# A change to a kernel

A Trainium2 kernel in Tile. Each change is traced through the code before it is run; then its result is given, and at the end why.

## The inputs

From the reference program:

~~~python
kernel_name = 'mk_prb_d1_jaxref_r4_4aa810'
~~~

The reference program's inputs, by name, type and shape:

~~~text
L0_attn_hidden_states: float32 [4, 1024, 512]
L0_attn_Wq: float32 [512, 2048]
L0_attn_bq: float32 [2048]
L0_attn_Wcmp: float32 [512, 1]
L0_attn_bcmp: float32 [1]
L0_attn_Wk: float32 [512, 128]
L0_attn_bk: float32 [128]
L0_attn_Wv: float32 [512, 128]
L0_attn_bv: float32 [128]
L0_attn_Wlk: float32 [512, 2048]
L0_attn_blk: float32 [2048]
L0_attn_Wlv: float32 [512, 2048]
L0_attn_blv: float32 [2048]
L0_attn_qn_w: float32 [128]
L0_attn_kn_w: float32 [128]
L0_attn_Wo: float32 [2048, 512]
L0_attn_bo: float32 [512]
L0_ffn_input2: float32 [512, 512]
L0_ffn_scale: float32 []
L0_ffn_scale1: float32 []
~~~

## The kernel

This version passes the check below.

~~~python
import math
from contextlib import ExitStack
import numpy as np
import concourse.bass as bass
import concourse.tile as tile
from concourse import mybir
from concourse.bass import ds, ts
from concourse.masks import make_identity
from concourse._compat import with_exitstack
F32 = mybir.dt.float32
BF16 = mybir.dt.bfloat16
U32 = mybir.dt.uint32
AF = mybir.ActivationFunctionType
ALU = mybir.AluOpType
AX = mybir.AxisListType
P = 128
D = 128
RATIO = 4
ROPE = 64
HALF = ROPE // 2
BLK = 32
NB = P // BLK
EPS_LN = 1e-5
EPS_RMS = 1e-6
NEG = -1e30
TAKEN = 3e38
TAKEN_FROM = 1e38
FP8_MIN_NORMAL = 2.0**-6
FP8_OVERFLOW = 1.1 * 2.0**119
@with_exitstack
def kernel_body(
    ctx: ExitStack,
    tc: tile.TileContext,
    hidden: bass.AP,
    Wq: bass.AP,
    bq: bass.AP,
    Wcmp: bass.AP,
    bcmp: bass.AP,
    Wk: bass.AP,
    bk: bass.AP,
    Wv: bass.AP,
    bv: bass.AP,
    Wlk: bass.AP,
    blk: bass.AP,
    Wlv: bass.AP,
    blv: bass.AP,
    qn_w: bass.AP,
    kn_w: bass.AP,
    Wo: bass.AP,
    bo: bass.AP,
    input2: bass.AP,
    scale: bass.AP,
    scale1: bass.AP,
    rope: bass.AP,
    rows: bass.AP,
    out: bass.AP,
):
    nc = tc.nc
    B, S, HID = hidden.shape
    NH = Wq.shape[1] // D
    KK = HID // P
    NCH = S // P
    NU = NH // 2
    NE = P // RATIO
    NT = B * NCH
    NN = NT * NU
    assert S // RATIO <= 2 * P and NU == 8 and HID == 512
    const = ctx.enter_context(tc.tile_pool(name="const", bufs=1))
    work = ctx.enter_context(tc.tile_pool(name="work", bufs=2))
    dram = ctx.enter_context(tc.tile_pool(name="dram", bufs=2, space=bass.MemoryType.DRAM))
    psum = ctx.enter_context(tc.tile_pool(name="psum", bufs=2, space=bass.MemoryType.PSUM))
    def blocks(v):
        return v.rearrange("p (b i) -> p b i", i=BLK)
    def scratch(name, shape=(P, 512), dtype=F32):
        return work.tile(list(shape), dtype, tag="scratch", name=name, bufs=2)
    def pp(name):
        return psum.tile([P, 512], F32, tag="pp", name=name, bufs=2)
    ctx.enter_context(tc.manual_schedule())
    x_tiles, angles = {}, {}
    def load_x(t, purpose):
        b, c = divmod(t, NCH)
        xt = work.tile([P, HID], F32, tag="x", name=f"x_{purpose}_{t}")
        nc.sync.dma_start(xt, hidden[b, ts(c, P), :])
        x_tiles[purpose, t] = xt
    def load_angles(t):
        c = t % NCH
        cs = work.tile([P, ROPE], F32, tag="cs", name=f"cs_{t}")
        nc.sync.dma_start(cs, rope[ts(c, P), :])
        cse = work.tile([NE, ROPE], F32, tag="cse", name=f"cse_{t}")
        nc.sync.dma_start(
            cse, rope.rearrange("(n r) f -> n r f", r=RATIO)[ts(c, NE), RATIO - 1, :]
        )
        angles[t] = (cs, cse)
    wqk_sb = [const.tile([P, KK, 512], F32, name=f"wqk_{u}") for u in range(NU)]
    wlv_sb = [const.tile([P, KK, 256], F32, name=f"wlv_{u}") for u in range(NU)]
    wo_sb = [const.tile([P, 2, HID], F32, name=f"wo_{u}") for u in range(NU)]
    def load_wqk(u, engine):
        for i, w in enumerate((Wq, Wlk)):
            engine.dma_start(
                wqk_sb[u][:, :, ts(i, 256)], w[:, ts(u, 256)].rearrange("(k p) n -> p k n", p=P)
            )
    def load_wlv(u, engine):
        engine.dma_start(wlv_sb[u], Wlv[:, ts(u, 256)].rearrange("(k p) n -> p k n", p=P))
    def load_wo(u, engine):
        engine.dma_start(wo_sb[u], Wo[ts(u, 256), :].rearrange("(h p) n -> p h n", p=P))
    wkv_sb = const.tile([P, KK, 2 * D + 1], F32, name="wkv_sb")
    bias_f = work.tile([P, 1024], F32, tag="probT", name="bias_f", bufs=1)[0:BLK, 0:512]
    bkv_sb = const.tile([NE, 2 * D], F32, name="bkv_sb")
    norm_w = const.tile([P, 2, D], F32, name="norm_w")
    bcmp_sb = const.tile([P, 1], F32, name="bcmp_sb")
    scales = const.tile([P, 2], F32, name="scales")
    blv_n = work.tile([P, 2, P], F32, tag="cT", name="blv_n", bufs=1)[0:NH, 0, :]
    load_x(0, "norm")
    nc.vector.memset(bias_f, 0.0)
    nc.scalar.dma_start(bias_f[0:NU, 0:256], bq.rearrange("(u n) -> u n", u=NU))
    nc.scalar.dma_start(bias_f[0:NU, 256:512], blk.rearrange("(u n) -> u n", u=NU))
    load_wqk(0, nc.sync)
    with nc.allow_non_contiguous_dma(reason="512 words once"):
        nc.scalar.dma_start(
            wkv_sb[:, :, 2 * D : 2 * D + 1], Wcmp.rearrange("(k p) o -> p k o", p=P)
        )
    nc.sync.dma_start(wkv_sb[:, :, 0:D], Wk.rearrange("(k p) n -> p k n", p=P))
    nc.sync.dma_start(wkv_sb[:, :, D : 2 * D], Wv.rearrange("(k p) n -> p k n", p=P))
    nc.scalar.dma_start(norm_w[:, 0, :], qn_w.partition_broadcast(P))
    nc.scalar.dma_start(norm_w[:, 1, :], kn_w.partition_broadcast(P))
    nc.scalar.dma_start(bcmp_sb, bcmp.partition_broadcast(P))
    load_wqk(1, nc.sync)
    load_angles(0)
    nc.scalar.dma_start(bkv_sb[:, 0:D], bk.partition_broadcast(NE))
    nc.scalar.dma_start(bkv_sb[:, D : 2 * D], bv.partition_broadcast(NE))
    load_x(1, "norm")
    load_wqk(2, nc.sync)
    load_wlv(0, nc.sync)
    load_wlv(1, nc.sync)
    load_wlv(2, nc.sync)
    load_angles(1)
    def late_loads():
        nc.scalar.dma_start(blv_n, blv.rearrange("(h d) -> h d", h=NH))
        nc.scalar.dma_start(scales[:, 0:1], scale.partition_broadcast(P))
        nc.scalar.dma_start(scales[:, 1:2], scale1.partition_broadcast(P))
    bias_b = const.tile([P, 512], BF16, name="bias_b")
    nc.vector.memset(bias_b, 0.0)
    nhalf = const.tile([P, 4], F32, name="nhalf")
    nc.vector.memset(nhalf, -0.5)
    logits = const.tile([P, BLK], F32, name="logits")
    nc.vector.memset(logits, 0.0)
    picks = const.tile([P, NE], F32, name="picks")
    ident = const.tile([P, P], F32, name="ident")
    make_identity(nc, ident)
    inv = const.tile([P, 1], F32, name="inv")
    sel = const.tile([P, NU], BF16, name="sel")
    mask_b = const.tile([P, 2 * P + NE], BF16, name="mask_b")
    bo_sb = const.tile([P, HID], F32, name="bo_sb")
    blvT = const.tile([P, NH], F32, name="blvT")
    def small_constants():
        nc.vector.tensor_scalar(
            norm_w[:, 0, :], norm_w[:, 0, :], 1.0 / math.sqrt(D), None, ALU.mult
        )
        part = work.tile([P, 1024], F32, tag="probB", name="part", bufs=1).bitcast(BF16)
        part = part[0:BLK, 0:512]
        nc.vector.tensor_copy(bias_b[0:BLK, :], bias_f)
        nc.vector.tensor_tensor(bias_f, bias_f, bias_b[0:BLK, :], ALU.subtract)
        nc.vector.tensor_copy(part, bias_f)
        nc.vector.tensor_copy(bias_b[BLK : 2 * BLK, :], part)
        nc.vector.tensor_tensor(bias_f, bias_f, part, ALU.subtract)
        nc.vector.tensor_copy(bias_b[2 * BLK : 3 * BLK, :], bias_f)
        nc.vector.tensor_tensor(
            sel, ident[:, 0:NU], ident[:, BLK : BLK + NU], ALU.add
        )
        nc.vector.tensor_tensor(
            sel, sel, ident[:, 2 * BLK : 2 * BLK + NU], ALU.add
        )
    def pick_tokens():
        nc.gpsimd.memset(picks, 1.0)
        for base, step, mult in ((0, -RATIO, 1), (RATIO - 1, RATIO, -1)):
            nc.gpsimd.affine_select(
                out=picks,
                in_=picks,
                compare_op=ALU.is_ge,
                fill=0.0,
                base=base,
                pattern=[[step, NE]],
                channel_multiplier=mult,
            )
    def masks():
        mask_f = scratch("mask_f")
        nc.gpsimd.memset(mask_f[:, 0 : 2 * P + NE], 0.0)
        for cols, step, base, mult in (
            (ds(0, P), 1, 0, -1),
            (ds(P, P), -1, 0, 1),
            (ds(2 * P, NE), -RATIO, 1 - RATIO, 1),
        ):
            n = NE if step == -RATIO else P
            nc.gpsimd.affine_select(
                out=mask_f[:, cols],
                in_=mask_f[:, cols],
                compare_op=ALU.is_ge,
                fill=NEG,
                base=base,
                pattern=[[step, n]],
                channel_multiplier=mult,
            )
        nc.vector.tensor_copy(mask_b, mask_f[:, 0 : 2 * P + NE])
    def late_constants():
        nc.scalar.dma_start(bo_sb, bo.partition_broadcast(P))
        nc.vector.tensor_tensor(inv, scales[:, 0:1], scales[:, 1:2], ALU.mult)
        nc.vector.reciprocal(inv, inv)
        bp = pp("blvT_ps")
        nc.tensor.transpose(bp[:, 0:NH], blv_n, ident[:NH, :NH])
        nc.scalar.activation(blvT, bp[:, 0:NH], AF.Copy, scale=0.5)
    first_row = {}
    def load_first_row(u):
        row = work.tile([P, 1024], F32, tag="probB", name=f"first_row_{u}", bufs=1)[:, 0:512]
        for i, w in enumerate((Wq, Wlk)):
            nc.sync.dma_start(row[:, ts(i, 256)], w[0, ts(u, 256)].partition_broadcast(P))
        first_row[u] = row
    def fold_first_row(u):
        w = wqk_sb[u]
        nc.vector.tensor_tensor(
            w, w, first_row.pop(u).unsqueeze(1).to_broadcast([P, KK, 512]), ALU.subtract
        )
        for i, bias in enumerate((bq, blk)):
            nc.sync.dma_start(
                w[0:1, 0, ts(i, 256)], bias[ts(u, 256)].partition_broadcast(1)
            )
    def quantize(dst, src, scalar, tag, m=None):
        v = scratch(f"qv_{tag}") if tag[0] == "x" else src
        if m is None:
            m = scratch(f"qm_{tag}")
        nc.vector.tensor_scalar(v, src, scalar, None, ALU.mult)
        nc.vector.tensor_scalar(
            m.bitcast(U32), v.bitcast(U32), 0x7F800000, None, ALU.bitwise_and
        )
        nc.vector.tensor_scalar(m, m, FP8_MIN_NORMAL, 1.5 * 2.0**20, ALU.max, ALU.mult)
        nc.gpsimd.tensor_tensor(v, v, m, ALU.add)
        yield
        nc.gpsimd.tensor_tensor(v, v, m, ALU.subtract)
        yield
        nc.gpsimd.tensor_scalar(m, v, FP8_OVERFLOW, 0.0, ALU.mult, ALU.mult)
        yield
        nc.gpsimd.tensor_tensor(dst, v, m, ALU.add)
        yield
    w2_sb = const.tile([P, KK, HID], BF16, name="w2_sb")
    w2_raw = [wo_sb[NU // 2 + k][:, 0, :] for k in range(KK)]
    def round_w2():
        for k in range(KK):
            spare = wo_sb[NU // 2 + k][:, 1, :]
            yield from quantize(w2_sb[:, k, :], w2_raw[k], scales[:, 1:2], f"w2_{k}", spare)
    def rstd_of(ss, n, mul, eps, name):
        r = work.tile([P, 4], F32, tag="rstd", name=name, bufs=4)
        r = r[: ss.shape[0], 0:n]
        nc.gpsimd.tensor_scalar(r, ss, mul, eps, ALU.mult, ALU.add)
        nc.gpsimd.tensor_tensor(r, r, nhalf[: ss.shape[0], 0:n], ALU.pow)
        return r
    def square_sum(acc, src, name):
        junk = work.tile([P, D], BF16, tag="junk", name=f"junk_{name}", bufs=1)
        nc.scalar.activation(junk[: src.shape[0]], src, AF.Square, accum_out=acc)
    def rotate(th, cs, nh, a, name):
        p = th.shape[0]
        a = a.rearrange("p (h t f) -> p h t f", h=nh, t=2)
        bb = work.tile([p, nh, 2, HALF], F32, tag=f"ropeb{nh}", name=f"rb_{name}", bufs=1)
        x12 = th[:, :, 0:ROPE].rearrange("p h (t f) -> p h t f", t=2)
        def wide(v):
            return v.unsqueeze(1).unsqueeze(1).to_broadcast([p, nh, 2, HALF])
        nc.gpsimd.tensor_tensor(bb, x12, wide(cs[:, HALF:ROPE]), ALU.mult)
        yield
        nc.vector.tensor_tensor(a, x12, wide(cs[:, 0:HALF]), ALU.mult)
        yield
        nc.vector.tensor_tensor(x12[:, :, 0, :], a[:, :, 0, :], bb[:, :, 1, :], ALU.subtract)
        nc.vector.tensor_tensor(x12[:, :, 1, :], a[:, :, 1, :], bb[:, :, 0, :], ALU.add)
    entries = {}
    chunks = {}
    def chunk_prep(t):
        b, c = divmod(t, NCH)
        xt = x_tiles.pop(("norm", t))
        if c == 0:
            entries[b] = (
                work.tile([P, 2 * P], F32, tag="ckT", name=f"ckT_{b}"),
                work.tile([P, 2, D], F32, tag="cv", name=f"cv_{b}"),
            )
        ckT, cv = entries[b]
        st = work.tile([P, 8], F32, tag="lnst", name=f"lnst_{t}")
        nc.vector.bn_stats(st[:, 0:6], xt)
        nc.vector.bn_aggr(st[:, 6:8], st[:, 0:6])
        r = rstd_of(st[:, 7:8], 1, 1.0, EPS_LN, f"lnr_{t}")
        yield "A0"
        if c == 0:
            nc.gpsimd.memset(cv, 0.0)
        yield "B0"
        xn = None
        if t:
            off = work.tile([P, 2], F32, tag="off", name=f"off_{t}")
            nc.gpsimd.tensor_scalar(off[:, 0:1], st[:, 6:7], -1.0, None, ALU.mult)
            nc.scalar.activation(
                xt, xt, AF.Identity, bias=off[:, 0:1], scale=1.0, accum_out=off[:, 1:2]
            )
            nc.gpsimd.tensor_scalar(off[:, 1:2], off[:, 1:2], 1.0 / HID, None, ALU.mult)
        else:
            xn = scratch(f"xn_{t}")
            nc.vector.tensor_scalar(xn, xt, st[:, 6:7], r, ALU.subtract, ALU.mult)
        yield "A1"
        if t:
            xn = scratch(f"xn_{t}")
            nc.vector.tensor_scalar(xn, xt, off[:, 1:2], r, ALU.subtract, ALU.mult)
        yield "B1"
        xp = pp(f"xp_{t}")
        for k in range(KK):
            nc.tensor.transpose(xp[:, ts(k, P)], xn[:, ts(k, P)], ident)
        yield "A2"
        xnT = work.tile([P, KK + 1, P], F32, tag="xnT", name=f"xnT_{t}")
        nc.scalar.copy(xnT[:, 0:KK, :].rearrange("p k s -> p (k s)"), xp)
        if t:
            nc.scalar.copy(xnT[:, KK, :], xp[:, 0:P])
            nc.vector.memset(xnT[0:1, KK, :], 1.0)
        chunks[t] = xnT
        yield "B2"
        yp = pp(f"yp_{t}")
        for k in range(KK):
            nc.tensor.matmul(
                yp[:, 0 : 2 * D + 1],
                xnT[:, k, :],
                wkv_sb[:, k, :],
                start=(k == 0),
                stop=(k == KK - 1),
            )
        yield "A3"
        y = scratch(f"y_{t}")[:, 0 : 2 * D + 1]
        nc.scalar.copy(y[:, 0 : 2 * D], yp[:, 0 : 2 * D])
        nc.gpsimd.memset(y[:, 2 * D : 2 * D + 1], 1.0)
        nc.vector.tensor_scalar(
            logits[:, 0:1], yp[:, 2 * D : 2 * D + 1], bcmp_sb, None, ALU.add
        )
        row = work.tile([P, 2, BLK], F32, tag="row", name=f"row_{t}", bufs=1)
        red = work.tile([P, BLK // RATIO], F32, tag="red", name=f"red_{t}", bufs=1)
        nc.vector.transpose(row[:, 0, :], logits)
        fours = row[:, 0, :].rearrange("p (n r) -> p n r", r=RATIO)
        nc.vector.tensor_reduce(red, fours, AX.X, ALU.max)
        nc.vector.tensor_tensor(
            fours, fours, red.unsqueeze(2).to_broadcast([P, BLK // RATIO, RATIO]), ALU.subtract
        )
        nc.scalar.activation(row[:, 0, :], row[:, 0, :], AF.Exp)
        yield "B3"
        yield "A4"
        spread_w = work.tile([P, NE], F32, tag="spread", name=f"spread_{t}", bufs=1)
        nc.vector.transpose(row[:, 1, :], row[:, 0, :])
        nc.vector.tensor_scalar(spread_w, picks, row[:, 1, 0:1], None, ALU.mult)
        yield "B4"
        ep = pp(f"ep_{t}")
        nc.tensor.matmul(ep[0:NE, 0 : 2 * D + 1], spread_w, y, start=True, stop=True)
        yield "A5"
        total = work.tile([NE, 1], F32, tag="total", name=f"total_{t}", bufs=1)
        kv = work.tile([NE, 2, D], F32, tag="kv", name=f"kv_{t}", bufs=1)
        nc.vector.reciprocal(total, ep[0:NE, 2 * D : 2 * D + 1])
        nc.vector.scalar_tensor_tensor(
            kv.rearrange("p h d -> p (h d)"),
            ep[0:NE, 0 : 2 * D],
            total,
            bkv_sb,
            ALU.mult,
            ALU.add,
        )
        yield "B5"
        g, o = divmod(c * NE, P)
        nc.scalar.copy(cv[o : o + NE, g, :], kv[:, 1, :])
        ess = work.tile([NE, 1], F32, tag="ess", name=f"ess_{t}", bufs=1)
        square_sum(ess, kv[:, 0, :], f"e{t}")
        er = rstd_of(ess, 1, 1.0 / D, EPS_RMS, f"er_{t}")
        yield "A6"
        yield "B6"
        ck = kv[:, 0:1, :]
        nc.vector.scalar_tensor_tensor(
            ck[:, 0, :], ck[:, 0, :], er, norm_w[0:NE, 1, :], ALU.mult, ALU.mult
        )
        ra = work.tile([NE, ROPE], F32, tag="ra_e", name=f"ra_e{t}", bufs=1)
        rotation = rotate(ck, angles[t][1], 1, ra, f"e{t}")
        next(rotation)
        next(rotation)
        yield "A7"
        for _ in rotation:
            pass
        yield "B7"
        cp = pp(f"cp_{t}")
        nc.tensor.transpose(cp[:, 0:NE], ck[:, 0, :], ident[:NE, :NE])
        yield "A8"
        nc.scalar.copy(ckT[:, ts(c, NE)], cp[:, 0:NE])
        yield "B8"
    def chunk_eight(t):
        yield
        xt, xnT = x_tiles["sum", t], chunks[t]
        x8 = work.tile([P, KK * P], BF16, tag="x8", name=f"x8_{t}", bufs=1)
        src = xnT[:, 0:KK, :].rearrange("p k s -> p (k s)")
        yield from quantize(x8, src, scales[:, 0:1], f"x_{t}")
        yield
        fp = pp(f"fp_{t}")
        for k in range(KK):
            nc.tensor.matmul(
                fp, x8[:, ts(k, P)], w2_sb[:, k, :], start=(k == 0), stop=(k == KK - 1)
            )
        yield
        f = scratch(f"f_{t}")
        nc.vector.scalar_tensor_tensor(f, fp, inv, bo_sb, ALU.mult, ALU.add)
        nc.gpsimd.tensor_tensor(xt, xt, f, ALU.add)
    units = {}
    def place(n):
        return divmod(n, NU)
    def queries(n):
        t, u = place(n)
        xnT = chunks[t]
        qp = psum.tile([P, 512], F32, tag="qp", name=f"qp_{n}")
        for k in range(KK):
            nc.tensor.matmul(
                qp,
                xnT[:, k if k or not t else KK, :],
                wqk_sb[u][:, k, :],
                start=(k == 0),
                stop=(t > 0 and k == KK - 1),
            )
        if not t:
            nc.tensor.matmul(
                qp, sel[:, u : u + 1].to_broadcast([P, P]), bias_b, start=False, stop=True
            )
        ss = work.tile([P, 4], F32, tag="ss", name=f"ss_{n}")
        units[n] = {"qp": qp, "ss": ss}
    def squares(n, heads):
        w = units[n]
        for i in heads:
            square_sum(w["ss"][:, i : i + 1], w["qp"][:, ts(i, D)], f"{n}_{i}")
    def spread(n):
        w = units[n]
        w["r"] = rstd_of(w["ss"], 4, 1.0 / D, EPS_RMS, f"r_{n}")
    def normalize(n, heads):
        w = units[n]
        qp, r = w["qp"], w["r"]
        if "th" not in w:
            w["th"] = work.tile([P, 4, D], F32, tag="th", name=f"th_{n}", bufs=1)
        th = w["th"]
        for i in heads:
            nc.vector.scalar_tensor_tensor(
                th[:, i, :],
                qp[:, ts(i, D)],
                r[:, i : i + 1],
                norm_w[:, i // 2, :],
                ALU.mult,
                ALU.mult,
            )
    def rotation_of(n):
        w = units[n]
        th = w["th"]
        w.pop("qp")
        thb = work.tile([P, NB, 2, 2 * BLK], F32, tag="thb", name=f"thb_{n}", bufs=1)
        spare = thb.rearrange("p b t x -> p (b t x)")[:, 0 : 4 * ROPE]
        w["rotation"] = rotate(th, angles[place(n)[0]][0], 4, spare, f"{n}")
        next(w["rotation"])
        w["thb"] = thb
    def go_on_rotating(n):
        next(units[n]["rotation"])
    def end_rotation(n):
        for _ in units[n].pop("rotation"):
            pass
    def by_dma(n):
        return NU <= n < NN - 1
    def turn_keys_here(n):
        w = units[n]
        th = w.pop("th")
        w.pop("thb")
        w["tq"] = tq = pp(f"tq_{n}")
        for i in range(4):
            nc.tensor.transpose(tq[:, ts(i, P)], th[:, i, :], ident)
    def keep_keys(n):
        w = units[n]
        tq = w.pop("tq").rearrange("p (t g a i) -> p t g a i", t=2, g=2, a=NB)
        qT, lkT = key_tiles(n)
        nc.scalar.copy(qT.rearrange("p a (i g) -> p g a i", g=2), tq[:, 0])
        nc.scalar.copy(lkT.rearrange("p a (g i) -> p g a i", g=2), tq[:, 1])
    def key_tiles(n):
        w = units[n]
        qT = work.tile([P, NB, 2 * BLK], F32, tag="qT", name=f"qT_{n}", bufs=3)
        lkT = work.tile([P, NB, 2 * BLK], F32, tag="lkT", name=f"lkT_{n}", bufs=NU + 3)
        w["qT"], w["lkT"] = qT.rearrange("p a (i g) -> p (a i) g", g=2), lkT
        return qT, lkT
    def turn_keys(n):
        w = units[n]
        th = w.pop("th").rearrange("p g (b i) -> p b g i", i=BLK)
        thb = w.pop("thb")
        nc.vector.transpose(
            thb[:, :, 0, :].rearrange("p b (i g) -> p b g i", g=2), th[:, :, 0:2, :]
        )
        nc.vector.transpose(
            thb[:, :, 1, :].rearrange("p b (g i) -> p b g i", g=2), th[:, :, 2:4, :]
        )
        turned = dram.tile([NB, NB, BLK, 4 * BLK], F32, tag="qk", name=f"qk_{n}")
        for a in range(NB):
            nc.sync.dma_start(
                turned[a].rearrange("b j x -> j b x"),
                thb[ds(a * BLK, BLK)].rearrange("p b t x -> p b (t x)"),
            )
        w["turned"] = turned
    def fetch_keys(n):
        w = units[n]
        turned = w.pop("turned").rearrange("a b j (t x) -> t (b j) a x", t=2)
        for tile_, of in zip(key_tiles(n), (0, 1)):
            nc.sync.dma_start(tile_, turned[of])
    def values_of(n):
        t, u = place(n)
        xnT = chunks[t]
        vp = pp(f"vp_{n}")
        for k in range(KK):
            nc.tensor.matmul(
                vp[:, 0:256],
                xnT[:, k, :],
                wlv_sb[u][:, k, :],
                start=(k == 0),
                stop=(k == KK - 1),
            )
        units[n]["vp"] = vp
    def keep_values(n):
        w = units[n]
        lv = work.tile([P, 2, D], F32, tag="lv", name=f"lv_{n}", bufs=NU + 2)
        nc.scalar.copy(lv.rearrange("p h d -> p (h d)"), w.pop("vp")[:, 0:256])
        w["lv"] = lv
    probs = [work.tile([P, 512], F32, name=f"prob_{h}", bufs=1) for h in range(2)]
    def columns(n):
        t, _ = place(n)
        c = t % NCH
        lo = 0 if c else P
        m = (c + 1) * NE
        return c, m, ds(lo, 2 * P - lo), ds(2 * P, m)
    def scores(n, h):
        t, _ = place(n)
        c, m, loc, spa = columns(n)
        w = units[n]
        qT, lkT = w["qT"], w["lkT"]
        ckT, _ = entries[t // NCH]
        if not h:
            w["sc"] = psum.tile([P, 2, 512], F32, tag="sc", name=f"sc_{n}", bufs=1)
        sc = w["sc"][:, h, :]
        q = qT[:, :, h]
        if c:
            nc.tensor.matmul(
                blocks(sc[:, 0:P]),
                q,
                units[n - NU]["lkT"][:, :, ds(h * BLK, BLK)],
                start=True,
                stop=True,
            )
        nc.tensor.matmul(
            blocks(sc[:, P : 2 * P]), q, lkT[:, :, ds(h * BLK, BLK)], start=True, stop=True
        )
        nc.tensor.matmul(sc[:, spa], q, ckT[:, 0:m], start=True, stop=True)
    def weigh(n):
        c, m, loc, spa = columns(n)
        w = units[n]
        sc = w.pop("sc")
        top = work.tile([P, 2, 8], F32, tag="top", name=f"top_{n}")
        neg = [
            [
                work.tile([P, 1], F32, tag=f"neg_{h}_{part}", name=f"neg_{h}_{part}_{n}")
                for part in range(2)
            ]
            for h in range(2)
        ]
        tot = work.tile([P, 2, 2], F32, tag="tot", name=f"tot_{n}")
        taken = work.tile([P, 2, 2 * P], BF16, tag="taken", name=f"taken_{n}", bufs=1)
        if n % (NU * NCH) == 0:
            for prob in probs:
                nc.gpsimd.memset(prob[:, 2 * P + NE : 4 * P], 0.0)
        for h in range(2):
            nc.vector.tensor_tensor_reduce(
                sc[:, h, loc],
                sc[:, h, loc],
                mask_b[:, loc],
                -1.0,
                TAKEN,
                ALU.add,
                ALU.min,
                neg[h][0],
            )
        last = sc[:, :, ds(2 * P + m - NE, NE)]
        nc.vector.tensor_tensor(
            last,
            last,
            mask_b[:, 2 * P : 2 * P + NE].unsqueeze(1).to_broadcast([P, 2, NE]),
            ALU.add,
        )
        for h in range(2):
            nc.vector.max(top[:, h, :], sc[:, h, spa])
            nc.vector.tensor_scalar(
                neg[h][1], top[:, h, 0:1], -1.0, 1e29, ALU.mult, ALU.min
            )
            nc.vector.match_replace(taken[:, h, 0:m], top[:, h, :], sc[:, h, spa], TAKEN)
        for h in range(2):
            nc.scalar.activation(
                probs[h][:, loc],
                sc[:, h, loc],
                AF.Exp,
                bias=neg[h][0],
                scale=-1.0,
                accum_out=tot[:, h, 0:1],
            )
            nc.scalar.activation(probs[h][:, spa], sc[:, h, spa], AF.Exp, bias=neg[h][1])
        w.update(tot=tot, taken=taken)
    def settle(n):
        c, m, loc, spa = columns(n)
        w = units[n]
        tot, taken = w["tot"], w.pop("taken")
        for h in range(2):
            nc.vector.scalar_tensor_tensor(
                probs[h][:, spa],
                taken[:, h, 0:m],
                TAKEN_FROM,
                probs[h][:, spa],
                ALU.is_ge,
                ALU.mult,
                accum_out=tot[:, h, 1:2],
            )
        nc.vector.tensor_scalar(tot, tot, 1e-9, None, ALU.max)
        nc.vector.reciprocal(tot, tot)
        for h in range(2):
            nc.vector.tensor_scalar(
                probs[h][:, spa], probs[h][:, spa], tot[:, h, 1:2], None, ALU.mult
            )
    def settle_window(n):
        _, _, loc, _ = columns(n)
        tot = units[n].pop("tot")
        for h in range(2):
            nc.scalar.mul(probs[h][:, loc], probs[h][:, loc], tot[:, h, 0:1])
    def parts_of(n):
        c, m, _, _ = columns(n)
        return range(0 if c else 1, 3 if m <= P else 4)
    def of_heads(tile_, n):
        g = 2 * len(parts_of(n))
        return tile_[:, 0 : NB * g * BLK].rearrange("p (b g i) -> p b g i", g=g, i=BLK)
    def turn(n):
        parts = parts_of(n)
        g = len(parts)
        pb = work.tile([P, 1024], F32, tag="probB", name=f"probB_{n}", bufs=1)
        pb = of_heads(pb, n)
        for h in range(2):
            prob = probs[h]
            nc.vector.transpose(
                pb[:, :, ds(h * g, g), :],
                prob[:, parts[0] * P : (parts[-1] + 1) * P].rearrange(
                    "p (g b i) -> p b g i", b=NB, i=BLK
                ),
            )
        turned = dram.tile([P, 1024], F32, tag="pr", name=f"pr_{n}")
        turned = turned[:, 0 : NB * 2 * g * BLK]
        nc.sync.dma_start(turned, pb.rearrange("p b g i -> p (b g i)"))
        units[n]["pr"] = turned
    def turn_here(n):
        w, parts = units[n], parts_of(n)
        g = len(parts)
        w["tp"] = []
        for h in range(2):
            prob = probs[h]
            if h and g == 2:
                tp = tp[:, g * P :]
            else:
                tp = pp(f"tp_{n}_{h}")
            for i in range(g):
                nc.tensor.transpose(tp[:, ts(i, P)], prob[:, ts(parts[i], P)], ident)
            w["tp"].append(tp[:, 0 : g * P])
    def keep_turned(n):
        w, g = units[n], len(parts_of(n))
        probT = work.tile([P, 1024], F32, tag="probT", name=f"probT_{n}", bufs=1)
        probT = of_heads(probT, n)
        for h, tp in enumerate(w.pop("tp")):
            nc.scalar.copy(
                probT[:, :, ds(h * g, g), :],
                tp.rearrange("p (g a i) -> p a g i", a=NB, i=BLK),
            )
        w["probT"] = probT
    def fetch(n):
        probT = work.tile([P, 1024], F32, tag="probT", name=f"probT_{n}", bufs=1)
        probT = of_heads(probT, n)
        turned = units[n].pop("pr").rearrange("(a j) (b x) -> b j a x", a=NB, b=NB)
        for b in range(NB):
            nc.sync.dma_start(
                probT[ds(b * BLK, BLK)].rearrange("j a g i -> j a (g i)"), turned[b]
            )
        units[n]["probT"] = probT
    def values(n):
        t, _ = place(n)
        _, cv = entries[t // NCH]
        w, parts = units[n], parts_of(n)
        cp = psum.tile([P, 2, P], F32, tag="ctx", name=f"cp_{n}", bufs=1)
        probT = w.pop("probT")
        for h in range(2):
            for i in parts:
                if i < 2:
                    v = (w if i else units[n - NU])["lv"][:, h, :]
                else:
                    v = cv[:, i - 2, :]
                nc.tensor.matmul(
                    blocks(cp[:, h, :]),
                    v,
                    probT[:, :, h * len(parts) + i - parts[0], :],
                    start=(i == parts[0]),
                    stop=(i == parts[-1]),
                )
        w["cp"] = cp
    def keep_context(n):
        _, u = place(n)
        w = units[n]
        cT = work.tile([P, 2, P], F32, tag="cT", name=f"cT_{n}", bufs=1)
        cp = w.pop("cp")
        for h in range(2):
            nc.scalar.activation(
                cT[:, h, :],
                cp[:, h, :],
                AF.Identity,
                bias=blvT[:, 2 * u + h : 2 * u + h + 1],
                scale=0.5,
            )
        w["cT"] = cT
    outs = {}
    def to_output(n):
        t, u = place(n)
        b, c = divmod(t, NCH)
        if u == 0:
            outs[t] = psum.tile([P, HID], F32, tag="out", name=f"op_{t}", bufs=1)
        op, cT = outs[t], units[n].pop("cT")
        for h in range(2):
            nc.tensor.matmul(
                op,
                cT[:, h, :],
                wo_sb[u][:, h, :],
                start=(u == 0 and h == 0),
                stop=(u == NU - 1 and h == 1),
            )
        if u == NU - 1:
            xt = x_tiles.pop(("sum", t))
            nc.vector.tensor_tensor(xt, xt, op, ALU.add)
            nc.sync.dma_start(out[b, ts(c, P), :], xt)
    running = []
    def steps(n=1):
        for g in running:
            for _ in range(n):
                next(g, None)
    def until(g, step):
        for at in g:
            if at == step:
                break
    def for_unit(n, *todo):
        if 0 <= n < NN:
            for f, *more in todo:
                f(n, *more)
    warm = pp("warm")
    for _ in range(12):
        nc.tensor.matmul(warm, bias_b[:, 0:P], bias_b, start=True, stop=True)
    first, rounding = chunk_prep(0), round_w2()
    until(first, "A1")
    until(first, "B2")
    small_constants()
    pick_tokens()
    masks()
    for s in range(-3, NN + 2):
        t, u = place(s)
        if s == -2 or u == 7 and 0 <= t and t + 2 < NT:
            running = [*running[-2:], chunk_prep(t + 2)]
        if u == 3 and 0 <= t < NT:
            load_x(t, "sum")
        if u == 5 and 0 <= t < NT:
            running = [*running[-2:], chunk_eight(t)]
        if u == 4 and 0 <= t and t + 2 < NT:
            load_x(t + 2, "norm")
        for_unit(s, (scores, 0), (scores, 1))
        for_unit(s - 2, (keep_context,))
        for_unit(s, (weigh,))
        if 0 <= s < NU - 1:
            for_unit(s + 1, (turn_keys_here,))
        for_unit(s + 3, (queries,))
        if s < 0:
            for_unit(s + 1, (turn_keys_here,))
            until(first, ("B3", "B6", "B7")[s + 3])
        for_unit(s + 2, (normalize, (0, 1, 2)))
        for_unit(s, (settle,))
        for_unit(s + 2, (normalize, (3,)), (rotation_of,))
        for_unit(s, (settle_window,))
        for_unit(s + 2, (go_on_rotating,))
        if by_dma(s):
            turn(s)
        steps()
        for_unit(s + 3, (squares, (0, 1, 2, 3)), (spread,))
        if s + 1 < NU:
            for_unit(s + 1, (keep_keys,))
        for_unit(s - 2, (to_output,))
        steps()
        for_unit(s + 2, (end_rotation,))
        if s + 2 >= NU:
            for_unit(s + 2, (turn_keys,))
        for_unit(s + 1, (values_of,))
        if s == -1:
            until(first, "B8")
        if not by_dma(s):
            for_unit(s, (turn_here,))
        for_unit(s - 1, (values,))
        if by_dma(s):
            fetch(s)
        else:
            for_unit(s, (keep_turned,))
        if s + 2 >= NU:
            for_unit(s + 2, (fetch_keys,))
        for_unit(s + 1, (keep_values,))
        if 0 <= s < NU:
            fold_first_row(s)
        if 0 <= s + 1 < NU:
            load_first_row(s + 1)
        if s < NU:
            if s == -2:
                late_loads()
            if s == -1:
                late_constants()
                for k in range(KK):
                    nc.scalar.dma_start(w2_raw[k], input2[ts(k, P), :])
            if 0 <= s < KK:
                for _ in range(4):
                    next(rounding, None)
            if 3 <= s + 6 < NU:
                load_wqk(s + 6, nc.scalar)
            if 3 <= s + 4 < NU:
                load_wlv(s + 4, nc.scalar)
            if 0 <= s + 1 < NU:
                load_wo(s + 1, nc.scalar)
        if u == 6 and 0 <= t and t + 2 < NT:
            load_angles(t + 2)
        units.pop(s - 1 - NU, None)
_INS = [
    "L0_attn_hidden_states", "L0_attn_Wq", "L0_attn_bq", "L0_attn_Wcmp", "L0_attn_bcmp",
    "L0_attn_Wk", "L0_attn_bk", "L0_attn_Wv", "L0_attn_bv", "L0_attn_Wlk", "L0_attn_blk",
    "L0_attn_Wlv", "L0_attn_blv", "L0_attn_qn_w", "L0_attn_kn_w", "L0_attn_Wo", "L0_attn_bo",
    "L0_ffn_input2", "L0_ffn_scale", "L0_ffn_scale1",
]
_OUTS = [((4, 1024, 512), "float32")]
def _constants(seq):
    freq = np.float32(1.0) / np.float32(10000.0) ** (
        np.arange(HALF, dtype=np.float32) * np.float32(2.0 / ROPE)
    )
    ang = np.arange(seq, dtype=np.float32)[:, None] * freq[None, :]
    rope = np.concatenate([np.cos(ang), np.sin(ang)], axis=1).astype(np.float32)
    r = np.arange(P) % 32
    rows = [(r // 3 == s) for s in range(3)] + [(r % 3 == k) for k in range(3)]
    return {"rope": rope, "rows": np.stack(rows, axis=1).astype(np.float32)}
def kernel(**inputs):
    import concourse.bacc as _bacc
    from concourse.bass_utils import run_bass_kernel_spmd as _run
    nc = _bacc.Bacc("TRN2", target_bir_lowering=False, num_devices=1)
    given = {name: np.ascontiguousarray(inputs[name]).reshape(np.shape(inputs[name]) or (1,)) for name in _INS}
    given.update(_constants(given[_INS[0]].shape[1]))
    arrays, args = {}, []
    for name, a in given.items():
        arrays[f"in_{name}_dram"] = a
        args.append(
            nc.dram_tensor(
                f"in_{name}_dram", a.shape, mybir.dt.from_np(a.dtype), kind="ExternalInput"
            ).ap()
        )
    for i, (shape, dtype) in enumerate(_OUTS):
        dt = mybir.dt.from_np(np.dtype(dtype))
        args.append(nc.dram_tensor(f"out_{i}_dram", shape, dt, kind="ExternalOutput").ap())
    with tile.TileContext(nc) as tc:
        kernel_body(tc, *args)
    r = _run(nc, [arrays], core_ids=[0])
    return r.results[0]["out_0_dram"]
~~~

## The check

Each version is built for the chip and then run in the instruction-level simulator with its race detector on. The run must end, and the outputs must be finite and agree with the reference within bounds. A version can fail by a data race, a semaphore race, a deadlock, NaN or inf, wrong values, a read of memory that it has not written, or a refusal by the build. The simulator fills memory that was never written with NaN and refuses most reads of bytes that still belong to an earlier tile. Tile gives a tile its slot at its first write; tiles of one tag take their slots in the order in which the code first writes them, while other ready work may be reordered; a deadlock over slots is found when the kernel is built.

## Change 1, to the kernel above

~~~diff
--- before.py
+++ after.py
@@ -766,13 +766,12 @@
             load_x(t + 2, "norm")
         for_unit(s, (scores, 0), (scores, 1))
         for_unit(s - 2, (keep_context,))
+        if s < NU - 1:
+            for_unit(s + 1, (turn_keys_here,), (keep_keys,))
         for_unit(s, (weigh,))
-        if 0 <= s < NU - 1:
-            for_unit(s + 1, (turn_keys_here,))
         for_unit(s + 3, (queries,))
         if s < 0:
-            for_unit(s + 1, (turn_keys_here,))
-            until(first, ("B3", "B6", "B7")[s + 3])
+            until(first, ("B3", "B6", "B8")[s + 3])
         for_unit(s + 2, (normalize, (0, 1, 2)))
         for_unit(s, (settle,))
         for_unit(s + 2, (normalize, (3,)), (rotation_of,))
@@ -782,16 +781,12 @@
             turn(s)
         steps()
         for_unit(s + 3, (squares, (0, 1, 2, 3)), (spread,))
-        if s + 1 < NU:
-            for_unit(s + 1, (keep_keys,))
         for_unit(s - 2, (to_output,))
         steps()
         for_unit(s + 2, (end_rotation,))
         if s + 2 >= NU:
             for_unit(s + 2, (turn_keys,))
         for_unit(s + 1, (values_of,))
-        if s == -1:
-            until(first, "B8")
         if not by_dma(s):
             for_unit(s, (turn_here,))
         for_unit(s - 1, (values,))
@@ -811,9 +806,10 @@
                 late_loads()
             if s == -1:
                 late_constants()
+            if s == 1:
                 for k in range(KK):
                     nc.scalar.dma_start(w2_raw[k], input2[ts(k, P), :])
-            if 0 <= s < KK:
+            if 2 <= s < 2 + KK:
                 for _ in range(4):
                     next(rounding, None)
             if 3 <= s + 6 < NU:
~~~

### Trace

1. The diff in order.
 - Hunk 1a: `turn_keys_here(s+1)` and `keep_keys(s+1)` now sit together after `keep_context(s-2)` and before `weigh(s)`. Touches PSUM tag `pp` (2 slots), and tags `th`, `thb`, `qT` (3), `lkT` (11).
 - Hunk 1b: at s=-1 `first` runs straight to "B8" after `queries(2)`. Touches `cp_0` (tag `pp`) and `ckT_0`.
 - Hunk 2: the old `keep_keys` after `squares` and the late `until(first, "B8")` go.
 - Hunk 3: the `w2_raw` loads move from s=-1 to s=1, and the `rounding` steps from s=0..3 to s=2..5. Touches `wo_sb[4..7]` and `w2_sb`.

2. Which units are turned here? The new test `s < NU - 1` covers s=-3..6. `for_unit` drops n<0, so s=-3 and s=-2 do nothing, s=-1 gives n=0 and s=6 gives n=7. Before, n=0 came through the `s < 0` branch, n=1..7 through `0 <= s < NU - 1`, and `keep_keys` through `s + 1 < NU`. The set 0..7 is unchanged. Units from 8 on take `turn_keys` and `fetch_keys` under `s + 2 >= NU`, starting at s=6. No unit is turned twice or missed.

3. Does `th` exist, and is it complete, at the earlier place? For n=0, `normalize` on heads 0..2 and head 3, `rotation_of`, `go_on_rotating` and `end_rotation` all run at s=-2, where `s + 2` is 0. At s=-1 `w.pop("th")` and `w.pop("thb")` therefore find keys, and the transposes follow both rotated halves. For n=4, everything runs at s=2 and the transpose at s=3. `th` has one slot: `th_{s+2}` is first written by `normalize(s+2)`, later in the iteration than the PE reads of `th_{s+1}`. Those transposes wait for nothing in that normalize, so no slot cycle forms.

4. Can the `pp` ring jam, with two slots and a tile written earlier than before? For s=-1 the first writes are: `warm`, `xp_0`, `yp_0` (s=-3), `ep_0` (s=-2), `tq_0`, `cp_0`, `vp_0`, `blvT_ps`. `tq_0` takes `yp_0`'s slot, whose readers, the scalar copy and the logits add, were issued at s=-3. `cp_0` takes that of `ep_0`, read by `reciprocal` and `scalar_tensor_tensor` at s=-2. `vp_0` takes `tq_0`'s slot, freed by `keep_keys(0)` already on ScalarE's queue. `blvT_ps` takes `cp_0`'s, freed by the `ckT` copy in "B8".

5. A middle trip, s=3: `tq_4` is written first. The last tiles of s=2 are `vp_3` and `tp_2_0` (with g=2 the second head uses `tp[:, g * P :]` of the same tile). They are released by `keep_values(3)` and `keep_turned(2)`, both issued at s=2. Then the preparation of chunk 1 writes `ep_1` in its A5 step and reads it in B5 of the same iteration. Tracing that generator from s=-2 gives A0/B0, A1/B1 at s=-1, A2/B2 at s=0, A3/B3 at s=1, A4/B4 at s=2, A5/B5 at s=3, A8/B8 at s=6. Its PSUM tiles open in an A step and are drained in the B step, so none crosses an iteration. `tq_4` used to stay open across the first `steps()`; it is now drained sooner, so pressure falls. The ring has an issued release before each reuse.

6. Could the queues block each other? At s the PE order is `scores(s)`, transposes of s+1, `queries(s+3)`. The ScalarE order is `keep_context(s-2)`, the two `keep_keys` copies, then the exponentials of `weigh(s)`. The copies wait for the transposes; those wait for `th` and an already scheduled slot release. The vector part of `weigh(s)` waits for scores and the mask only. `queries(2)` at s=-1 reuses `qp_0`, last read by `normalize(0)` and `squares(0)` in earlier iterations. Every wait points to an earlier line, so no cycle exists.

7. Are `qT` slots overwritten under a reader? `key_tiles(s+1)` reuses `qT_{s-2}`. `scores(s-2)` was its last reader, two iterations back. At s=6 `keep_keys(7)` takes `qT_4`'s slot and later `fetch_keys(8)` takes `qT_5`'s, read at s=5. The order of first writes 0..7, 8 is as before. With 11 slots, `lkT_11` is the first to reuse one, that of `lkT_0`; its later reader is `scores(8)`, and `fetch_keys(11)` comes at s=9. This closes.

8. Is `cp_0` legal before the old place? B7 finishes the rotation of `ck`; the transpose reads `ck[:, 0, :]` after it, and the copy writes `ckT[:, 0:32]`. `scores(0)` reads columns 0..31 (m=32) at s=0. `until` breaks the loop while `first` is still referenced, and nothing resumes it later. Nothing between the old and new place, `normalize(1)` to `values_of(0)`, writes `kv`, `ra_e` or `ckT_0`.

9. Does the delayed rounding collide with `load_wo`? `w2_raw[k]` is `wo_sb[4+k][:, 0, :]`, and the spare is `[:, 1, :]`. `load_wo(s + 1)` fills `wo_4` at s=3, `wo_5` at s=4, `wo_6` at s=5, `wo_7` at s=6. `quantize` has four yields, the last after the write of `dst`, so four `next` calls complete one k per iteration: k=0 at s=2, k=1 at s=3, k=2 at s=4, k=3 at s=5. Each is one iteration ahead of the load that overwrites its tile; the `rounding` lines also precede `load_wo` in the body. In program order the loads are write-after-read on tracked tiles. The raw loads at s=1 precede the first read at s=2, and `load_wo(2)`, issued at s=1, touches another tile. The spare is written whole by `bitwise_and` before it is read.

10. Is `w2_sb` complete before use? `chunk_eight(0)` starts at s=5: its first yield and first quantize yield fall there, two more at s=6, the `dst` yield and the bare yield at s=7, and the matmul with `w2_sb[:, k, :]` at s=8. The last write, k=3, is issued at the end of s=5. `scales` is loaded at s=-2 by `late_loads`. The final weights also arrive in time: `wo_4` is loaded at s=3 and read by `to_output(4)` at s=6; `wo_7` at s=6, read at s=9.

11. New operands: none. The same instructions run on the same engines with the same shapes; PSUM remains pp 2, qp 2, sc 2, ctx 1, out 1, which is 8 banks. Arithmetic is the same, so values do not shift.

12. Weighing: the riskiest new access is the rounding's in-place work in `wo_sb[4+k]`, only one iteration ahead of the weight load. It is closed by `if 2 <= s < 2 + KK:` standing before `load_wo(s + 1, nc.scalar)`, with k done at s=2+k and the load at s=3+k. The `pp` ring closes too. The forecast is that the version passes.

Verdict before the run: it passes the check (chance of passing: 93 in 100).

### Result

The version passed the check.

## Why change 1 passed

A near version read memory that it had not written, or went out of bounds:

~~~text
RuntimeError: Attempt to read data for sbuf tensor ckT_0_164 (id: 56) accessed memory that's uninitialized
~~~

From that version to this one:

~~~diff
--- before.py
+++ after.py
@@ -772,5 +772,5 @@
         for_unit(s + 3, (queries,))
         if s < 0:
-            until(first, ("B3", "B6", "A8")[s + 3])
+            until(first, ("B3", "B6", "B8")[s + 3])
         for_unit(s + 2, (normalize, (0, 1, 2)))
         for_unit(s, (settle,))
~~~

The easiest place to break is the compressed key tile of the first chunk. After the change the line in the `s < 0` block, `until(first, ("B3", "B6", "B8")[s + 3])`, is the last one that advances `first`, because the later `until(first, "B8")` is removed. In `chunk_prep` the transpose into `cp` comes before `yield "A8"`, and `nc.scalar.copy(ckT[:, ts(c, NE)], cp[:, 0:NE])` comes between "A8" and "B8". Stopping at "B8" therefore issues the copy at s=-1. At s=0 `scores(0, 0)` reads `ckT[:, 0:m]` with m=32, exactly the 32 columns written.

The near version stopped at "A8". The copy was never issued, since `first` is not in `running` and nothing else resumes it. The message names `ckT_0_164` as uninitialized; the reader is likely the sparse matmul in `scores(0, 0)`. The rule is from the code: a generator issues nothing beyond the yield at which it is left. That unwritten memory is caught is the message's.

The moved rounding also holds: slice k is finished at s=2+k, `load_wo` overwrites `wo_sb[4 + k]` at s=3+k, and the first matmul on `w2_sb` comes at s=8.

The trace in hindsight. The forecast was right. Step 8 decided it: it follows the copy into `ckT[:, 0:32]`, the read with m=32 at s=0, and notes that nothing resumes `first` later. Step 12 ranks the rounding as riskiest; the near run failed on `ckT` instead.

Step 6 is false in "waits for scores and the mask only". The `neg_{h}_{part}` tiles have two slots, so the vector writes at s also wait for the ScalarE exponentials of s-2, and `taken`, with one slot, waits for `settle(s - 1)`. Both lie in earlier iterations, so its finding stands.

The pass settles the `pp` ring and the queue order of steps 4 to 6 for the build and the simulator; the chip was not run.

To carry over. When a change removes the last resumption of a generator that issues instructions, check that the label at which the remaining call stops lies after the write that a later reader needs, not only after the step that feeds it.
